# A change to a kernel

A Trainium2 kernel in raw Bass. Each change is traced through the code before it is run; then its result is given, and at the end why.

## The inputs

From the reference program:

~~~python
kernel_name = 'mk_gnn_preln_d2_gnn_r32_db7d26'
~~~

The reference program's inputs, by name, type and shape:

~~~text
x: float32 [96, 1024]
src: int32 [1632]
dst: int32 [1632]
edge_type_5: int32 [1632]
edge_type_8: int32 [1632]
L0_gnn_edge_type_weights: float32 [4]
L0_gnn_wq: float32 [1024, 1024]
L0_gnn_bq: float32 [1024]
L0_gnn_wk: float32 [1024, 1024]
L0_gnn_bk: float32 [1024]
L0_gnn_wv: float32 [1024, 1024]
L0_gnn_bv: float32 [1024]
L0_gnn_wiq: float32 [1024, 1024]
L0_gnn_biq: float32 [1024]
L0_gnn_wik: float32 [1024, 1024]
L0_gnn_bik: float32 [1024]
L0_gnn_wiv: float32 [1024, 1024]
L0_gnn_biv: float32 [1024]
L0_gnn_wo: float32 [1024, 1024]
L0_gnn_bo: float32 [1024]
L1_gnn_weight: float32 [8, 1024, 1024]
L1_gnn_root: float32 [1024, 1024]
L1_gnn_bias: float32 [1024]
L1_gnn_w_gate: float32 [2048, 1024]
L1_gnn_b_gate: float32 [1024]
~~~

## The kernel

This version passes the check below.

~~~python
from contextlib import ExitStack
import numpy as np
import concourse.bass as bass
from concourse import mybir
F32 = mybir.dt.float32
F32R = mybir.dt.float32r
F16 = mybir.dt.float16
I32 = mybir.dt.int32
ALU = mybir.AluOpType
ACT = mybir.ActivationFunctionType
AX = mybir.AxisListType
P = 128
LN_EPS = 1e-5
NO_EDGE = -1e30
WQ, WK, WIQ, WIK, WV, WIV, WO, ROOT, REL0 = range(9)
RELATIONS = 8
WG_X, WG_U = REL0 + RELATIONS, REL0 + RELATIONS + 1
PIECES = 4
SEQUENCE = [WQ, WK, WIQ, WIK, WV, WIV, WO, ROOT, WG_X, *range(REL0, REL0 + RELATIONS), WG_U]
KINDS = [0, 2, 1, 3]
KINDS_WIV = [0, 1, 2, 3]
SLOTS = 10
PACK = 2048
def kind_of(n):
    return (KINDS_WIV if SEQUENCE[n // PIECES] == WIV else KINDS)[n % PIECES]
def transfers(n):
    if n == 0:
        return [slice(0, P)]
    return [slice(j, P, 4) for j in range(4)]
def landed(n):
    return 16 * sum(len(transfers(i)) for i in range(n % SLOTS, n + 1, SLOTS))
B_Q, B_K, B_IQ, B_IK, B_V, B_IV, B_O, B_U, B_Z = range(9)
TAKEN = [WQ, WK, WIQ, WIK, WV, WIV, WO, REL0 + RELATIONS - 1]
def gnn_kernel(nc, x, weights, biases, edge_columns, edge_rows, type_weights, out):
    N, D = x.shape
    C = D // P
    HALF = D // 2
    CH = C // 2
    R = RELATIONS
    HEADS = 16
    HD = D // HEADS
    HH = HEADS // 2
    HQ = HH // 2
    EP = edge_columns.shape[0]
    EC = edge_columns.shape[1] // 4
    E = EP * EC
    BANK_CHUNKS = EC // 4
    SCALE = float(HD) ** -0.5
    N_PIECES = PIECES * len(SEQUENCE)
    TW = N * CH
    NB = biases.shape[0]
    assert D == 1024 and N % 32 == 0 and N <= P and EC == 16 and EP <= P
    assert weights.shape[0] == N_PIECES
    assert E < PACK and R == 8
    with ExitStack() as ctx:
        def sb(name, shape, dt=F32):
            return ctx.enter_context(nc.sbuf_tensor(name, shape, dt))
        def sem(name):
            return ctx.enter_context(nc.semaphore(name))
        raw = sb("raw", [P, SLOTS, CH * HALF])
        x_sb = sb("x_sb", [N, D])
        rows = sb("rows", [N, D])
        v2 = sb("v2", [P, D])
        out_rows = sb("out_rows", [N, D])
        hT = sb("hT", [P, C * N])
        qT = sb("qT", [P, C * N])
        kT = sb("kT", [P, C * N])
        q2T = sb("q2T", [P, C * N])
        k2T = sb("k2T", [P, C * N])
        xT = sb("xT", [P, C * N])
        uT = sb("uT", [P, C * N])
        gateT = sb("gateT", [P, C * N])
        baseT = sb("baseT", [P, C * N])
        outT = sb("outT", [P, C * N])
        mean = sb("mean", [P, C, R * N])
        centredT, squareT, h2T = qT, q2T, kT
        chunk_sum = k2T[:, 0:4 * N].rearrange("p (t n) -> p t n", n=N)
        x1_diag, x1_scale = k2T[0:N, 4 * N:5 * N], k2T[:, 5 * N:6 * N]
        inv_width = sb("inv_width", [P, HD])
        rT = uT
        scale_diag, scale_all = k2T[0:N, 0:N], k2T[:, N:2 * N]
        attn = sb("attn", [N, HEADS * N])
        attnT = sb("attnT", [N, HEADS * N])
        msgs = [sb(f"msgs_{s}", [N, D], F32R) for s in ("high", "low")]
        counts = sb("counts", [N, R * N], F32R)
        per_count = sb("per_count", [P, R * N])
        packed = sb("packed", [N, TW], I32)
        packed_low = sb("packed_low", [N, TW], I32)
        packed_high = sb("packed_high", [N, TW], I32)
        bias_rows = sb("bias_rows", [NB * C, P])
        bias_cols = sb("bias_cols", [P, NB * C])
        ident = sb("ident", [P, P])
        ones = sb("ones", [P, P], F32R)
        pow_args = sb("pow_args", [N, 2])
        stats = sb("stats", [N, 2, 6])
        ones_f = sb("ones_f", [N, P])
        moments = sb("moments", [N, 4])
        row_max = sb("row_max", [N, HEADS])
        row_sum = sb("row_sum", [N, HEADS])
        row_inv = sb("row_inv", [N, HEADS])
        edge_i = sb("edge_i", [EP, 4 * EC], I32)
        edge_f = sb("edge_f", [EP, 4 * EC])
        edge_tmp = sb("edge_tmp", [EP, 8 * EC])
        key_mul = sb("key_mul", [2, EP], F16)
        node_iota = sb("node_iota", [EP, TW], F16)
        src_hot = sb("src_hot", [EP, EC, N], F16)
        dst_hot = sb("dst_hot", [EP, EC, N], F16)
        base_i = sb("base_i", [EP, EC], I32)
        tw_in = sb("tw_in", [N, 4])
        tw = sb("tw", [N, 16])
        mask = sb("mask", [N, N])
        mask_t = sb("mask_t", [N, 4, N])
        code_i = sb("code_i", [N, N], I32)
        code_f = sb("code_f", [N, N])
        code_m = sb("code_m", [N, 2, N])
        row_i = mean[0:2, :, :].rearrange("p c n -> p (c n)").bitcast(I32)[:, 0:E]
        row_h = out_rows[0:2, :].bitcast(F16)[:, 0:E]
        iota_i = per_count[0:EP, 0:TW].bitcast(I32)
        same_key = v2[0:EP, :].bitcast(F16)[:, 0:EC * EP].rearrange("p (c e) -> p c e", e=EP)
        rel_hot = mean[0:EP, :, :].rearrange("p c n -> p (c n)").bitcast(F16)[:, 0:EC * TW]\
            .rearrange("p (e n) -> p e n", n=TW)
        acc = [ctx.enter_context(nc.psum_tensor(f"acc{i}", [P, 2, HALF], F32)) for i in range(2)]
        turn = ctx.enter_context(nc.psum_tensor("turn", [P, 2, HALF], F32))
        side = ctx.enter_context(nc.psum_tensor("side", [P, 2, HALF], F32))
        x_landed = [sem(f"x_landed{b}") for b in range(2)]
        bias_landed = sem("bias_landed")
        rows_landed = sem("rows_landed")
        edges_landed = sem("edges_landed")
        types_landed = sem("types_landed")
        raw_landed = [sem(f"raw_landed{s}") for s in range(SLOTS)]
        out_landed = sem("out_landed")
        piece_used = sem("piece_used")
        consts_ready = sem("consts_ready")
        vec = sem("vec")
        pool = sem("pool")
        x_turned = sem("x_turned")
        x_biased = sem("x_biased")
        bias_turned = sem("bias_turned")
        bias_ready = sem("bias_ready")
        moments_ready = sem("moments_ready")
        scale_ready = sem("scale_ready")
        diag_ready = sem("diag_ready")
        scale_shown = sem("scale_shown")
        scale_taken = sem("scale_taken")
        h_scaled = sem("h_scaled")
        normed = sem("normed")
        h_turned = sem("h_turned")
        h_ready = sem("h_ready")
        taken = sem("taken")
        edges_ready = sem("edges_ready")
        row_ready = sem("row_ready")
        iota_made = sem("iota_made")
        iota_ready = sem("iota_ready")
        keys_shown = sem("keys_shown")
        keys_compared = sem("keys_compared")
        same_masked = sem("same_masked")
        dup_found = sem("dup_found")
        code_ready = sem("code_ready")
        src_hot_ready = sem("src_hot_ready")
        dst_equal = sem("dst_equal")
        dst_hot_ready = sem("dst_hot_ready")
        rel_hot_ready = sem("rel_hot_ready")
        codes_shown = sem("codes_shown")
        codes_taken = sem("codes_taken")
        code_decoded = sem("code_decoded")
        type_w_ready = sem("type_w_ready")
        soft = sem("soft")
        mask_ready = sem("mask_ready")
        counted = sem("counted")
        counts_split = sem("counts_split")
        counts_taken = sem("counts_taken")
        totals_shown = sem("totals_shown")
        totals_taken = sem("totals_taken")
        per_count_ready = sem("per_count_ready")
        scores_shown = sem("scores_shown")
        scores_taken = sem("scores_taken")
        max_ready = sem("max_ready")
        shifted = sem("shifted")
        exp_ready = sem("exp_ready")
        inv_ready = sem("inv_ready")
        probs_ready = sem("probs_ready")
        attn_turned = sem("attn_turned")
        v2_turned = sem("v2_turned")
        v2_ready = sem("v2_ready")
        mixed = sem("mixed")
        mix_ready = sem("mix_ready")
        rows_turned = sem("rows_turned")
        chunks_summed = sem("chunks_summed")
        mean_shown = sem("mean_shown")
        centred = sem("centred")
        r_ready = sem("r_ready")
        squared = sem("squared")
        squares_summed = sem("squares_summed")
        var_shown = sem("var_shown")
        var_ready = sem("var_ready")
        x1_diag_ready = sem("x1_diag_ready")
        x1_scale_shown = sem("x1_scale_shown")
        h2_ready = sem("h2_ready")
        root_taken = sem("root_taken")
        msgs_high = sem("msgs_high")
        msgs_low = sem("msgs_low")
        sums_shown = sem("sums_shown")
        mean_ready = sem("mean_ready")
        sums_taken = sem("sums_taken")
        mean_later = sem("mean_later")
        tanh_ready = sem("tanh_ready")
        gate_ready = sem("gate_ready")
        z_taken = sem("z_taken")
        z_shown = sem("z_shown")
        out_made = sem("out_made")
        out_turned = sem("out_turned")
        out_ready = sem("out_ready")
        out_first = sem("out_first")
        out_last = sem("out_last")
        def edges(k):
            return edge_f[:, k * EC:(k + 1) * EC]
        src_f, dst_f, type5_f, type8_f = (edges(k) for k in range(4))
        tmp = [edge_tmp[:, k * EC:(k + 1) * EC] for k in range(8)]
        key_f, rel_key_f, code_e, base_f, dup_f, zero_f, rel_step_f, upper_f = tmp
        def first_piece(m):
            return PIECES * SEQUENCE.index(m)
        def done_at(m, b):
            return first_piece(m) + (2 + 2 * b if m == WIV else 3 + b)
        def taken_at(m, b):
            return 2 * TAKEN.index(m) + b + 1
        def bank(t, b):
            return t[:, b, 0:TW]
        def half(t, b):
            return t[:, b * TW:(b + 1) * TW]
        def cols(t, b):
            return t[:, b * HALF:(b + 1) * HALF]
        def fourth(t, q):
            return t[:, q * D // 4:(q + 1) * D // 4]
        def h_turn(q):
            return (turn, acc[1])[q // 2][:, q % 2, 0:2 * N]
        def by_chunk(ap):
            return ap.rearrange("p (c n) -> p c n", n=N)
        def bias_of(m, b):
            at = m * C + b * CH
            return bias_cols[:, at:at + CH].rearrange("p (c a) -> p c a", a=1).to_broadcast([P, CH, N])
        block = ctx.enter_context(nc.Block())
        @block.sync
        def _(sp):
            def fetch(n):
                where = PIECES * SEQUENCE[n // PIECES] + kind_of(n)
                if n >= SLOTS:
                    sp.wait_ge(piece_used, n - SLOTS + 1)
                for part in transfers(n):
                    sp.dma_start(raw[part, n % SLOTS, :], weights[where, part]).then_inc(raw_landed[n % SLOTS], 16)
            sp.dma_start(cols(x_sb, 0), cols(x, 0)).then_inc(x_landed[0], 16)
            for n in range(N_PIECES):
                fetch(n)
            sp.wait_ge(out_first, 2)
            sp.dma_start(cols(out, 0), cols(out_rows, 0)).then_inc(out_landed, 16)
            sp.wait_ge(out_last, 1)
            sp.dma_start(out[:, D - P:D], out_rows[:, D - P:D]).then_inc(out_landed, 16)
            sp.wait_ge(out_landed, 48)
        @block.gpsimd
        def _(gp):
            own = [0]
            def step(ins):
                own[0] += 1
                ins.then_inc(pool, 1)
                gp.wait_ge(pool, own[0])
            step(gp.memset(ident[:, :], 0.0))
            gp.affine_select(out=ident[:, :], in_=ident[:, :], compare_op=ALU.not_equal, fill=1.0, base=0,
                             pattern=[[-1, P]], channel_multiplier=1).then_inc(consts_ready, 1)
            gp.memset(ones[:, :].bitcast(F32), 1.0).then_inc(consts_ready, 1)
            gp.memset(ones_f[:, :], 1.0).then_inc(consts_ready, 1)
            gp.memset(inv_width[:, :], 1.0 / D).then_inc(consts_ready, 1)
            gp.memset(pow_args[:, 0:1], LN_EPS).then_inc(consts_ready, 1)
            gp.memset(pow_args[:, 1:2], -0.5).then_inc(consts_ready, 1)
            gp.iota(iota_i, [[1, TW]], base=0, channel_multiplier=0).then_inc(iota_made, 1)
            gp.wait_ge(consts_ready, 6)
            def inverse_root():
                gp.tensor_tensor(moments[:, 3:4], moments[:, 2:3], pow_args[:, 1:2],
                                 ALU.pow).then_inc(scale_ready, 1)
            gp.wait_ge(moments_ready, 1)
            step(gp.tensor_tensor(moments[:, 2:3], moments[:, 1:2], pow_args[:, 0:1], ALU.add))
            inverse_root()
            step(gp.memset(key_mul[:, :], 1.0))
            gp.memset(key_mul[0:1, :], float(N)).then_inc(edges_ready, 1)
            gp.wait_ge(edges_landed, 16)
            step(gp.tensor_copy(edge_f[:, :], edge_i[:, :]))
            step(gp.tensor_scalar(zero_f, src_f, float(N), None, ALU.mult))
            gp.tensor_tensor(key_f, zero_f, dst_f, ALU.add).then_inc(edges_ready, 1)
            step(gp.tensor_scalar(upper_f, type8_f, float(R // 2), float(R // 2), ALU.is_ge, ALU.mult))
            gp.tensor_scalar(rel_step_f, upper_f, (PACK - 1) / (R // 2), 1.0, ALU.mult, ALU.add).then_inc(edges_ready, 1)
            step(gp.tensor_tensor(dup_f, type8_f, upper_f, ALU.subtract))
            step(gp.tensor_scalar(dup_f, dup_f, float(N), None, ALU.mult))
            gp.tensor_tensor(rel_key_f, dup_f, dst_f, ALU.add).then_inc(edges_ready, 1)
            step(gp.tensor_scalar(zero_f, type5_f, 0.0, 4.0, ALU.is_equal, ALU.mult))
            step(gp.tensor_tensor(code_e, type5_f, zero_f, ALU.add))
            step(gp.iota(base_i[:, :], [[8, EC]], base=8, channel_multiplier=0))
            step(gp.tensor_copy(base_f, base_i[:, :]))
            step(gp.tensor_tensor(code_e, code_e, base_f, ALU.add))
            gp.wait_ge(keys_compared, 4)
            gp.affine_select(out=same_key[:, :, :], in_=same_key[:, :, :], compare_op=ALU.is_gt, fill=0.0,
                             base=0, pattern=[[0, EC], [1, EP]], channel_multiplier=-1).then_inc(same_masked, 1)
            gp.wait_ge(dup_found, 1)
            step(gp.tensor_scalar(zero_f, dup_f, 0.0, None, ALU.is_equal))
            gp.tensor_tensor(code_e, code_e, zero_f, ALU.mult).then_inc(code_ready, 1)
            gp.wait_ge(code_decoded, 1)
            gp.wait_ge(type_w_ready, 1)
            step(gp.tensor_scalar(code_m[:, 0, :], code_f[:, :], 0.0, 4.0, ALU.is_equal, ALU.mult))
            step(gp.tensor_tensor(code_m[:, 1, :], code_m[:, 0, :], ident[0:N, 0:N], ALU.mult))
            step(gp.tensor_tensor(code_m[:, 0, :], code_f[:, :], code_m[:, 1, :], ALU.add))
            gp.tensor_scalar(mask[:, :], code_m[:, 0, :], 0.0, NO_EDGE, ALU.is_equal, ALU.mult).then_inc(pool, 1)
            for k in range(4):
                gp.tensor_scalar(mask_t[:, k, :], code_m[:, 0, :], float(k + 1), tw[:, 12 + k:13 + k],
                                 ALU.is_equal, ALU.mult).then_inc(pool, 1)
            own[0] += 5
            gp.wait_ge(pool, own[0])
            for k in range(3):
                step(gp.tensor_tensor(mask[:, :], mask[:, :], mask_t[:, k, :], ALU.add))
            gp.tensor_tensor(mask[:, :], mask[:, :], mask_t[:, 3, :], ALU.add).then_inc(mask_ready, 1)
            gp.wait_ge(var_ready, 1)
            inverse_root()
            gp.wait_ge(per_count_ready, 4)
            for c in range(C):
                gp.wait_ge(sums_taken, c + 1)
                gp.tensor_tensor(mean[:, c, TW:2 * TW], mean[:, c, TW:2 * TW], half(per_count, 1),
                                 ALU.mult).then_inc(mean_later, 1)
        @block.scalar
        def _(act):
            act.dma_start(cols(x_sb, 1), cols(x, 1)).then_inc(x_landed[1], 16)
            act.dma_start(bias_rows[:, :], biases.rearrange("m (c p) -> (m c) p", p=P)).then_inc(bias_landed, 16)
            act.dma_start(row_i, edge_rows).then_inc(rows_landed, 16)
            act.dma_start(edge_i[:, :], edge_columns).then_inc(edges_landed, 16)
            act.dma_start(tw_in[:, :], type_weights.to_broadcast([N, 4])).then_inc(types_landed, 16)
            act.wait_ge(bias_turned, 1)
            act.activation(bias_cols[:, :], acc[1][:, 1, 0:NB * C], ACT.Copy).then_inc(bias_ready, 1)
            for q in range(4):
                act.wait_ge(h_turned, q + 1)
                act.activation(rT[:, 2 * q * N:2 * (q + 1) * N], h_turn(q), ACT.Copy).then_inc(h_ready, 1)
            act.wait_ge(rows_landed, 16)
            act.activation(row_h, row_i, ACT.Copy).then_inc(row_ready, 1)
            act.wait_ge(iota_made, 1)
            act.activation(node_iota[:, :], iota_i, ACT.Copy).then_inc(iota_ready, 1)
            act.wait_ge(types_landed, 16)
            act.activation(tw[:, 0:4], tw_in[:, :], ACT.Abs).then_inc(soft, 1)
            act.activation(tw[:, 8:12], tw_in[:, :], ACT.Relu).then_inc(soft, 1)
            act.wait_ge(soft, 2)
            act.activation(tw[:, 4:8], tw[:, 0:4], ACT.Exp, scale=-1.0).then_inc(soft, 1)
            act.wait_ge(soft, 3)
            act.activation(tw[:, 0:4], tw[:, 4:8], ACT.Ln, bias=1.0).then_inc(soft, 1)
            def exponentials(h):
                act.wait_ge(shifted, h + 1)
                span = attn[:, h * HH * N:(h + 1) * HH * N]
                act.activation(span, span, ACT.Exp).then_inc(exp_ready, 1)
            def take_v2(b):
                act.wait_ge(v2_turned, b + 1)
                act.activation(cols(v2, b)[0:N, :], acc[0][0:N, b, :], ACT.Copy).then_inc(v2_ready, 1)
            def take_mix(b):
                act.wait_ge(mixed, b + 1)
                act.activation(half(hT, b), bank(turn, b), ACT.Copy).then_inc(mix_ready, 1)
            exponentials(0)
            exponentials(1)
            take_v2(0)
            take_mix(0)
            take_v2(1)
            take_mix(1)
            for b in range(2):
                act.wait_ge(centred, b + 1)
                act.activation(half(hT, b), half(centredT, b), ACT.Relu).then_inc(r_ready, 1)
            for b in range(2):
                act.activation(half(squareT, b), half(centredT, b), ACT.Square).then_inc(squared, 1)
            act.wait_ge(counts_split, 1)
            act.activation(half(counts, 0), packed_low[:, :], ACT.Copy).then_inc(counts_taken, 1)
            act.wait_ge(counts_split, 2)
            act.activation(half(counts, 1), packed_high[:, :], ACT.Copy, scale=1.0 / PACK).then_inc(counts_taken, 1)
            act.wait_ge(totals_shown, 1)
            act.activation(per_count[:, :].rearrange("p (b n) -> p b n", b=2), side[:, :, 0:TW],
                           ACT.Copy).then_inc(totals_taken, 1)
            for b in range(2):
                act.wait_ge(rows_turned, b + 1)
                act.activation(cols(msgs[0], b), turn[0:N, b, :], ACT.Copy).then_inc(msgs_high, 1)
            for c in range(C):
                act.wait_ge(sums_shown, 2 * c + 2)
                act.activation(mean[:, c, TW:2 * TW], bank((turn, side)[c % 2], 1), ACT.Copy).then_inc(sums_taken, 1)
            for b in range(2):
                act.wait_ge(taken, taken_at(TAKEN[-1], b))
                act.activation(half(gateT, b), half(uT, b), ACT.Tanh).then_inc(tanh_ready, 1)
            act.wait_ge(out_turned, 1)
            act.activation(fourth(out_rows, 0), turn[0:N, 0, 0:D // 4], ACT.Copy).then_inc(out_first, 1)
            act.wait_ge(out_turned, 2)
            act.activation(out_rows[:, HALF:D - P], turn[0:N, 1, 0:3 * P], ACT.Copy).then_inc(out_ready, 1)
            act.wait_ge(out_ready, 1)
            act.dma_start(out[:, HALF:D - P], out_rows[:, HALF:D - P]).then_inc(out_landed, 16)
            act.wait_ge(out_landed, 48)
        @block.vector
        def _(dve):
            own = [0]
            def step(ins):
                own[0] += 1
                ins.then_inc(vec, 1)
                dve.wait_ge(vec, own[0])
            def take(m, b, dst, bias):
                dve.wait_ge(piece_used, done_at(m, b))
                a = acc[1 if SEQUENCE.index(m) % 2 or m >= ROOT else 0]
                dve.tensor_tensor(by_chunk(half(dst, b)), by_chunk(bank(a, b)), bias_of(bias, b),
                                  ALU.add).then_inc(taken, 1)
            def take_both(m, dst, bias):
                for b in range(2):
                    take(m, b, dst, bias)
            def aggregate():
                own[0] += 2
                dve.wait_ge(vec, own[0])
                return dve.bn_aggr(moments[:, 0:2], stats[:, :, :])
            for b in range(2):
                dve.wait_ge(x_landed[b], 16)
                dve.bn_stats(stats[:, b, :], cols(x_sb, b)).then_inc(vec, 1)
            aggregate().then_inc(moments_ready, 1)
            dve.wait_ge(moments_ready, 1)
            for q in range(4):
                dve.tensor_scalar(fourth(rows, q), fourth(x_sb, q), moments[:, 0:1], 0.0,
                                  ALU.subtract, ALU.max).then_inc(normed, 1)
            dve.wait_ge(scale_ready, 1)
            dve.tensor_scalar(scale_diag[:, :], ident[0:N, 0:N], moments[:, 3:4], None,
                              ALU.mult).then_inc(diag_ready, 1)
            dve.wait_ge(bias_ready, 1)
            for b in range(2):
                dve.wait_ge(x_turned, b + 1)
                dve.tensor_tensor(by_chunk(half(xT, b)), by_chunk(bank(side, b)), bias_of(B_O, b),
                                  ALU.add).then_inc(x_biased, 1)
            def compare_keys(r):
                dve.wait_ge(keys_shown, r + 1)
                if r == 0:
                    dve.wait_ge(edges_ready, 2)
                shown = (turn, side)[r]
                for b in range(2):
                    c = (2 * r + b) * BANK_CHUNKS
                    key = key_f[:, c:c + BANK_CHUNKS].rearrange("p (c a) -> p c a", a=1)
                    dve.tensor_tensor(same_key[:, c:c + BANK_CHUNKS, :],
                                      shown[0:EP, b, 0:BANK_CHUNKS * EP].rearrange("p (c e) -> p c e", e=EP),
                                      key.to_broadcast([EP, BANK_CHUNKS, EP]),
                                      ALU.is_equal).then_inc(keys_compared, 1)
            def one_hot(dst, node, done):
                dve.tensor_tensor(dst[:, :, :],
                                  node_iota[:, 0:N].rearrange("p (a n) -> p a n", a=1).to_broadcast([EP, EC, N]),
                                  node.rearrange("p (c a) -> p c a", a=1).to_broadcast([EP, EC, N]),
                                  ALU.is_equal).then_inc(done, 1)
            compare_keys(0)
            compare_keys(1)
            dve.wait_ge(scale_shown, 1)
            dve.tensor_copy(scale_all[:, :], acc[1][:, 0, 0:N]).then_inc(scale_taken, 1)
            dve.wait_ge(scale_taken, 1)
            scale_of_chunks = scale_all[:, :].rearrange("p (a n) -> p a n", a=1).to_broadcast([P, CH, N])
            dve.wait_ge(h_ready, 4)
            for b in range(2):
                dve.tensor_tensor(by_chunk(half(hT, b)), by_chunk(half(rT, b)), scale_of_chunks,
                                  ALU.mult).then_inc(h_scaled, 1)
            def take_scaled(m, b, dst, bias):
                dve.wait_ge(piece_used, done_at(m, b))
                step(dve.tensor_tensor(by_chunk(half(dst, b)), by_chunk(bank(acc[0], b)), scale_of_chunks, ALU.mult))
                dve.tensor_tensor(by_chunk(half(dst, b)), by_chunk(half(dst, b)), bias_of(bias, b),
                                  ALU.add).then_inc(taken, 1)
            dve.wait_ge(iota_ready, 1)
            one_hot(src_hot, src_f, src_hot_ready)
            one_hot(dst_hot, dst_f, dst_equal)
            take_scaled(WQ, 0, qT, B_Q)
            dve.wait_ge(same_masked, 1)
            dve.tensor_reduce(dup_f, same_key[:, :, :], AX.X, ALU.max).then_inc(dup_found, 1)
            take_scaled(WQ, 1, qT, B_Q)
            dve.wait_ge(code_ready, 1)
            dve.wait_ge(dst_equal, 1)
            dve.tensor_tensor(dst_hot[:, :, :], dst_hot[:, :, :],
                              code_e.rearrange("p (c a) -> p c a", a=1).to_broadcast([EP, EC, N]),
                              ALU.mult).then_inc(dst_hot_ready, 1)
            take_both(WK, kT, B_K)
            def take_codes(r):
                dve.wait_ge(codes_shown, r + 1)
                dve.tensor_reduce(code_m[:, r, :],
                                  (side, turn)[r][0:N, :, 0:TW].rearrange("p b (c d) -> p d b c", d=N), AX.XY,
                                  ALU.max).then_inc(codes_taken, 1)
            def rel_one_hot(c):
                dve.tensor_scalar(rel_hot[:, c, :], node_iota[:, :], rel_key_f[:, c:c + 1], rel_step_f[:, c:c + 1],
                                  ALU.is_equal, ALU.mult).then_inc(rel_hot_ready, 1)
            take_codes(0)
            take_codes(1)
            dve.wait_ge(codes_taken, 2)
            step(dve.tensor_tensor(code_i[:, :], code_m[:, 0, :], code_m[:, 1, :], ALU.max))
            step(dve.tensor_scalar(code_i[:, :], code_i[:, :], 7, None, ALU.bitwise_and))
            dve.tensor_copy(code_f[:, :], code_i[:, :]).then_inc(code_decoded, 1)
            dve.wait_ge(soft, 4)
            dve.tensor_tensor(tw[:, 12:16], tw[:, 0:4], tw[:, 8:12], ALU.add).then_inc(type_w_ready, 1)
            dve.wait_ge(edges_ready, 4)
            for c in range(EC // 2):
                rel_one_hot(c)
            take_both(WIQ, q2T, B_IQ)
            for c in range(EC // 2, EC):
                rel_one_hot(c)
            take_both(WIK, k2T, B_IK)
            def head_rows(h):
                return attn[:, h * HH * N:(h + 1) * HH * N].rearrange("p (j m) -> p j m", m=N)
            def spread(t, h):
                return t[:, h * HH:(h + 1) * HH].rearrange("p (j a) -> p j a", a=1).to_broadcast([N, HH, N])
            def take_scores(h):
                dve.wait_ge(scores_shown, h + 1)
                for b in range(2):
                    at = (2 * h + b) * HQ * N
                    dve.scalar_tensor_tensor(
                        out=attn[:, at:at + HQ * N].rearrange("p (j m) -> p j m", m=N),
                        in0=(side, turn)[h][0:N, b, 0:HQ * N].rearrange("p (j m) -> p j m", m=N), scalar=SCALE,
                        in1=mask[:, :].rearrange("p (a m) -> p a m", a=1).to_broadcast([N, HQ, N]),
                        op0=ALU.mult, op1=ALU.add).then_inc(scores_taken, 1)
                dve.wait_ge(scores_taken, 2 * h + 2)
                dve.tensor_reduce(row_max[:, h * HH:(h + 1) * HH], head_rows(h), AX.X,
                                  ALU.max).then_inc(max_ready, 1)
                dve.wait_ge(max_ready, h + 1)
                dve.tensor_tensor(head_rows(h), head_rows(h), spread(row_max, h),
                                  ALU.subtract).then_inc(shifted, 1)
            def divide_by_sums(h):
                dve.wait_ge(exp_ready, h + 1)
                span = slice(h * HH, (h + 1) * HH)
                step(dve.tensor_reduce(row_sum[:, span], head_rows(h), AX.X, ALU.add))
                dve.reciprocal(row_inv[:, span], row_sum[:, span]).then_inc(inv_ready, 1)
                dve.wait_ge(inv_ready, h + 1)
                dve.tensor_tensor(head_rows(h), head_rows(h), spread(row_inv, h), ALU.mult).then_inc(probs_ready, 1)
            dve.wait_ge(mask_ready, 1)
            take_scores(0)
            take_scores(1)
            take(WV, 0, qT, B_V)
            divide_by_sums(0)
            take(WV, 1, qT, B_V)
            divide_by_sums(1)
            def squares(t, i, j):
                return t[32 * i:32 * (i + 1), :].rearrange("p (j m) -> p j m", m=N)[:, :, 32 * j:32 * (j + 1)]
            dve.wait_ge(probs_ready, 2)
            for i in range(N // 32):
                for j in range(N // 32):
                    dve.transpose(squares(attnT, j, i), squares(attn, i, j)).then_inc(attn_turned, 1)
                    if i == 1 and j == 0:
                        take(WIV, 0, kT, B_IV)
            take(WIV, 1, kT, B_IV)
            def sum_chunks(to, src, done):
                dve.tensor_reduce(chunk_sum[:, to, :], src.rearrange("p (c n) -> p n c", n=N), AX.X,
                                  ALU.add).then_inc(done, 1)
            sum_chunks(0, xT, vec)
            own[0] += 1
            for b in range(2):
                dve.wait_ge(piece_used, done_at(WO, b))
                if b == 0:
                    sum_chunks(1, bank(acc[0], b), vec)
                    own[0] += 1
                    dve.wait_ge(vec, own[0])
                    dve.tensor_tensor(chunk_sum[:, 0, :], chunk_sum[:, 0, :], chunk_sum[:, 1, :],
                                      ALU.add).then_inc(chunks_summed, 1)
                else:
                    sum_chunks(2, bank(acc[0], b), chunks_summed)
                dve.tensor_tensor(half(xT, b), bank(acc[0], b), half(xT, b), ALU.add).then_inc(taken, 1)
            dve.wait_ge(taken, taken_at(WO, 1))
            dve.wait_ge(mean_shown, 1)
            for b in range(2):
                dve.tensor_tensor(by_chunk(half(centredT, b)), by_chunk(half(xT, b)),
                                  turn[:, 0, 0:N].rearrange("p (a n) -> p a n", a=1).to_broadcast([P, CH, N]),
                                  ALU.subtract).then_inc(centred, 1)
            dve.wait_ge(squared, 2)
            sum_chunks(3, squareT, squares_summed)
            dve.wait_ge(counted, EC)
            step(dve.tensor_copy(packed[:, :], side[0:N, 0, 0:TW]))
            dve.tensor_scalar(packed_low[:, :], packed[:, :], PACK - 1, None, ALU.bitwise_and).then_inc(counts_split, 1)
            dve.wait_ge(counts_split, 1)
            dve.tensor_tensor(packed_high[:, :], packed[:, :], packed_low[:, :], ALU.subtract).then_inc(counts_split, 1)
            dve.wait_ge(var_shown, 1)
            dve.tensor_scalar(moments[:, 2:3], turn[0:N, 1, 0:1], LN_EPS, None, ALU.add).then_inc(var_ready, 1)
            dve.wait_ge(scale_ready, 2)
            dve.tensor_scalar(x1_diag[:, :], ident[0:N, 0:N], moments[:, 3:4], None,
                              ALU.mult).then_inc(x1_diag_ready, 1)
            dve.wait_ge(x1_scale_shown, 1)
            step(dve.tensor_copy(x1_scale[:, :], turn[:, 1, 0:N]))
            x1_scales = x1_scale[:, :].rearrange("p (a n) -> p a n", a=1).to_broadcast([P, CH, N])
            dve.wait_ge(r_ready, 2)
            for b in range(2):
                dve.tensor_tensor(by_chunk(half(h2T, b)), by_chunk(half(hT, b)), x1_scales,
                                  ALU.mult).then_inc(h2_ready, 1)
            dve.wait_ge(totals_taken, 1)
            step(dve.tensor_scalar(per_count[:, :], per_count[:, :], 1.0, None, ALU.max))
            def invert_counts(q):
                span = per_count[:, q * 2 * N:(q + 1) * 2 * N]
                dve.reciprocal(span, span).then_inc(per_count_ready, 1)
            def take_root(b):
                dve.wait_ge(piece_used, done_at(ROOT, b))
                step(dve.tensor_tensor(by_chunk(half(uT, b)), by_chunk(bank(acc[1], b)), x1_scales, ALU.mult))
                dve.tensor_tensor(by_chunk(half(uT, b)), by_chunk(half(uT, b)), bias_of(B_U, b),
                                  ALU.add).then_inc(root_taken, 1)
            invert_counts(0)
            for b in range(2):
                dve.wait_ge(msgs_high, b + 1)
                dve.tensor_tensor(cols(msgs[1], b), turn[0:N, b, :], cols(msgs[0], b).bitcast(F32),
                                  ALU.subtract).then_inc(msgs_low, 1)
            take_root(0)
            invert_counts(1)
            take_root(1)
            dve.wait_ge(per_count_ready, 2)
            def take_sums(c):
                dve.wait_ge(sums_shown, 2 * c + 1)
                dve.tensor_tensor(mean[:, c, 0:TW], bank((turn, side)[c % 2], 0), half(per_count, 0),
                                  ALU.mult).then_inc(mean_ready, 1)
            for c in range(C):
                take_sums(c)
            invert_counts(2)
            invert_counts(3)
            for b in range(2):
                dve.wait_ge(piece_used, done_at(WG_X, b))
                dve.tensor_tensor(by_chunk(half(outT, b)), by_chunk(bank(acc[0], b)), bias_of(B_Z, b),
                                  ALU.add).then_inc(z_taken, 1)
            for b in range(2):
                dve.tensor_tensor(half(baseT, b), half(xT, b), half(h2T, b), ALU.add).then_inc(vec, 1)
            own[0] += 2
            dve.wait_ge(root_taken, 2)
            for b in range(2):
                dve.wait_ge(piece_used, done_at(TAKEN[-1], b))
                dve.tensor_tensor(half(uT, b), bank(acc[1], b), half(uT, b), ALU.add).then_inc(taken, 1)
            dve.wait_ge(z_taken, 2)
            for b in range(2):
                dve.wait_ge(tanh_ready, b + 1)
                step(dve.tensor_tensor(half(gateT, b), half(gateT, b), half(h2T, b), ALU.subtract))
                step(dve.tensor_tensor(half(outT, b), half(gateT, b), half(outT, b), ALU.mult))
                step(dve.tensor_tensor(half(baseT, b), half(baseT, b), half(outT, b), ALU.add))
            def make_out(z, first, chunks):
                span = slice(first * N, (first + chunks) * N)
                step(dve.tensor_tensor(outT[:, span], z, gateT[:, span], ALU.mult))
                dve.tensor_tensor(outT[:, span], outT[:, span], baseT[:, span], ALU.add).then_inc(out_made, 1)
            dve.wait_ge(piece_used, done_at(WG_U, 0))
            make_out(bank(acc[0], 0), 0, CH)
            dve.wait_ge(z_shown, 1)
            make_out(acc[0][:, 1, 0:2 * N], CH, 2)
            dve.wait_ge(z_shown, 2)
            make_out(side[:, 0, 0:N], CH + 2, 1)
            dve.wait_ge(z_shown, 3)
            make_out(side[:, 1, 0:N], CH + 3, 1)
            dve.wait_ge(out_turned, 1)
            dve.tensor_copy(fourth(out_rows, 1), acc[1][0:N, 1, 0:D // 4]).then_inc(out_first, 1)
            dve.wait_ge(out_turned, 3)
            dve.tensor_copy(out_rows[:, D - P:D], acc[1][0:N, 0, 0:P]).then_inc(out_last, 1)
        @block.tensor
        def _(pe):
            def piece(n, moving, a, opens=True, closes=True):
                s, kind = n % SLOTS, kind_of(n)
                b, k0 = kind // 2, CH * (kind % 2)
                pe.wait_ge(raw_landed[s], landed(n))
                for c in range(CH):
                    for k in range(CH):
                        for g in range(2):
                            at = k * HALF + c * P + g * HD
                            mm = pe.matmul(a[g * HD:(g + 1) * HD, b, c * N:(c + 1) * N], raw[:, s, at:at + HD],
                                           moving(k0 + k), start=opens and k0 == 0 and c == 0 and k == 0,
                                           stop=closes and k0 > 0 and c == CH - 1 and k == CH - 1)
                mm.then_inc(piece_used, 1)
            def of(t):
                return lambda k: t[:, k * N:(k + 1) * N]
            def turn_rows(dst, b, src, done):
                for c in range(CH):
                    t = pe.transpose(dst[:, b, c * N:(c + 1) * N],
                                     src[:, (b * CH + c) * P:(b * CH + c + 1) * P], ident[0:N, 0:N])
                t.then_inc(done, 1)
            def turn_columns(dst, b, src, done):
                for c in range(CH):
                    t = pe.transpose(dst[0:N, b, c * P:(c + 1) * P],
                                     src[:, (b * CH + c) * N:(b * CH + c + 1) * N], ident[:, :])
                t.then_inc(done, 1)
            def show_keys(r):
                if r == 0:
                    pe.wait_ge(edges_ready, 1)
                    pe.wait_ge(row_ready, 1)
                else:
                    pe.wait_ge(x_biased, 2)
                w = BANK_CHUNKS * EP
                for b in range(2):
                    mm = pe.matmul((turn, side)[r][0:EP, b, 0:w], key_mul[:, :],
                                   row_h[:, (2 * r + b) * w:(2 * r + b + 1) * w], start=True, stop=True)
                mm.then_inc(keys_shown, 1)
            def show_codes(r):
                if r == 0:
                    pe.wait_ge(keys_compared, 4)
                    pe.wait_ge(src_hot_ready, 1)
                    pe.wait_ge(dst_hot_ready, 1)
                for j in range(EC // 2):
                    c = r * EC // 2 + j
                    mm = pe.matmul((side, turn)[r][0:N, j // CH, (j % CH) * N:(j % CH + 1) * N], src_hot[:, c, :],
                                   dst_hot[:, c, :], start=True, stop=True)
                mm.then_inc(codes_shown, 1)
            def count(c):
                if c == 0:
                    pe.wait_ge(rel_hot_ready, EC)
                pe.matmul(side[0:N, 0, 0:TW], src_hot[:, c, :], rel_hot[:, c, :], start=c == 0,
                          stop=c == EC - 1).then_inc(counted, 1)
            def show_scores(h):
                pe.wait_ge(taken, taken_at(WIK, h))
                if h == 0:
                    pe.wait_ge(codes_taken, 2)
                for j in range(HQ):
                    for odd in range(2):
                        rows_ = slice(odd * HD, (odd + 1) * HD)
                        at = slice((h * HQ + j) * N, (h * HQ + j + 1) * N)
                        mm = pe.matmul((side, turn)[h][0:N, odd, j * N:(j + 1) * N], q2T[rows_, at], k2T[rows_, at],
                                       start=True, stop=True)
                mm.then_inc(scores_shown, 1)
            def turn_v2(b):
                pe.wait_ge(taken, taken_at(WIV, b))
                turn_columns(acc[0], b, kT, v2_turned)
            def mix_values(h):
                pe.wait_ge(v2_ready, h + 1)
                if h == 0:
                    pe.wait_ge(scores_taken, 4)
                    pe.wait_ge(attn_turned, 9)
                for j in range(HQ):
                    for odd in range(2):
                        head = h * HH + 2 * j + odd
                        at = (h * HH + odd * HQ + j) * N
                        mm = pe.matmul(turn[odd * HD:(odd + 1) * HD, h, j * N:(j + 1) * N],
                                       v2[0:N, head * HD:(head + 1) * HD], attnT[:, at:at + N],
                                       start=True, stop=True)
                mm.then_inc(mixed, 1)
            pe.wait_ge(consts_ready, 1)
            for b in range(2):
                pe.wait_ge(x_landed[b], 16)
                turn_rows(side, b, x_sb, x_turned)
            pe.wait_ge(bias_landed, 16)
            pe.transpose(acc[1][:, 1, 0:NB * C], bias_rows[:, :], ident[0:NB * C, 0:NB * C]).then_inc(bias_turned, 1)
            for q in range(4):
                pe.wait_ge(normed, q + 1)
                if q == 3:
                    pe.wait_ge(bias_ready, 1)
                for c in range(2):
                    t = pe.transpose(h_turn(q)[:, c * N:(c + 1) * N], rows[:, (2 * q + c) * P:(2 * q + c + 1) * P],
                                     ident[0:N, 0:N])
                t.then_inc(h_turned, 1)
            n = first_piece(WQ)
            pe.wait_ge(h_ready, 2)
            piece(n, of(rT), acc[0])
            show_keys(0)
            show_keys(1)
            pe.wait_ge(diag_ready, 1)
            pe.wait_ge(h_ready, 4)
            pe.matmul(acc[1][:, 0, 0:N], ones_f[:, :], scale_diag[:, :], start=True, stop=True).then_inc(scale_shown, 1)
            piece(n + 1, of(rT), acc[0])
            piece(n + 2, of(rT), acc[0])
            piece(n + 3, of(rT), acc[0])
            n = first_piece(WK)
            pe.wait_ge(h_scaled, 2)
            pe.wait_ge(scale_taken, 1)
            for j in range(PIECES):
                piece(n + j, of(hT), acc[1])
            show_codes(0)
            show_codes(1)
            n = first_piece(WIQ)
            pe.wait_ge(taken, taken_at(WQ, 0))
            piece(n, of(qT), acc[0])
            pe.wait_ge(taken, taken_at(WQ, 1))
            piece(n + 1, of(qT), acc[0])
            piece(n + 2, of(qT), acc[0])
            piece(n + 3, of(qT), acc[0])
            n = first_piece(WIK)
            pe.wait_ge(taken, taken_at(WK, 0))
            piece(n, of(kT), acc[1])
            pe.wait_ge(taken, taken_at(WK, 1))
            piece(n + 1, of(kT), acc[1])
            piece(n + 2, of(kT), acc[1])
            piece(n + 3, of(kT), acc[1])
            n = first_piece(WV)
            pe.wait_ge(taken, taken_at(WIQ, 1))
            piece(n, of(hT), acc[0])
            show_scores(0)
            show_scores(1)
            piece(n + 1, of(hT), acc[0])
            piece(n + 2, of(hT), acc[0])
            piece(n + 3, of(hT), acc[0])
            n = first_piece(WIV)
            pe.wait_ge(taken, taken_at(WV, 0))
            piece(n, of(qT), acc[1])
            pe.wait_ge(taken, taken_at(WV, 1))
            piece(n + 1, of(qT), acc[1])
            piece(n + 2, of(qT), acc[1])
            turn_v2(0)
            piece(n + 3, of(qT), acc[1])
            mix_values(0)
            turn_v2(1)
            n = first_piece(WO)
            pe.wait_ge(mix_ready, 1)
            piece(n, of(hT), acc[0])
            mix_values(1)
            piece(n + 1, of(hT), acc[0])
            pe.wait_ge(mix_ready, 2)
            piece(n + 2, of(hT), acc[0])
            piece(n + 3, of(hT), acc[0])
            def average(to, part, first, last):
                for g in range(2):
                    mm = pe.matmul(to[g * HD:(g + 1) * HD, :], inv_width[:, :], chunk_sum[:, part, :], start=first,
                                   stop=last)
                return mm
            pe.wait_ge(chunks_summed, 1)
            average(turn[:, 0, 0:N], 0, True, False)
            for c in range(3):
                count(c)
            pe.wait_ge(chunks_summed, 2)
            average(turn[:, 0, 0:N], 2, False, True).then_inc(mean_shown, 1)
            for c in range(3, EC):
                count(c)
            def sum_messages(c):
                if c == 0:
                    pe.wait_ge(msgs_low, 2)
                    pe.wait_ge(counts_taken, 2)
                elif c == 1:
                    pe.wait_ge(totals_taken, 1)
                for s in range(2):
                    for b in range(2):
                        if c >= 2 and s == 0:
                            pe.wait_ge((mean_ready, sums_taken)[b], c - 1)
                        mm = pe.matmul(bank((turn, side)[c % 2], b), msgs[s][:, c * P:(c + 1) * P], half(counts, b),
                                       start=s == 0, stop=s == 1)
                        if s == 1:
                            mm.then_inc(sums_shown, 1)
            n = first_piece(ROOT)
            pe.wait_ge(r_ready, 1)
            piece(n, of(hT), acc[1])
            pe.wait_ge(squares_summed, 1)
            pe.matmul(turn[0:N, 1, 0:1], chunk_sum[:, 3, :], inv_width[:, 0:1], start=True,
                      stop=True).then_inc(var_shown, 1)
            piece(n + 1, of(hT), acc[1])
            pe.wait_ge(x1_diag_ready, 1)
            pe.matmul(turn[:, 1, 0:N], ones_f[:, :], x1_diag[:, :], start=True, stop=True).then_inc(x1_scale_shown, 1)
            pe.wait_ge(counts_taken, 2)
            for b in range(2):
                mm = pe.matmul(bank(side, b), ones[0:N, :], half(counts, b), start=True, stop=True)
            mm.then_inc(totals_shown, 1)
            pe.wait_ge(r_ready, 2)
            piece(n + 2, of(hT), acc[1])
            for b in range(2):
                pe.wait_ge(h2_ready, b + 1)
                turn_columns(turn, b, h2T, rows_turned)
            piece(n + 3, of(hT), acc[1])
            n = first_piece(WG_X)
            for j in range(PIECES):
                piece(n + j, of(h2T), acc[0])
                if j == 1:
                    for c in range(C):
                        sum_messages(c)
            def of_mean(r):
                return lambda k: mean[:, k, r * N:(r + 1) * N]
            for r in range(R):
                n = first_piece(REL0 + r)
                for j in range(PIECES):
                    if r == 0 and j < 2:
                        pe.wait_ge(root_taken, j + 1)
                    if r == 0 and j % 2 == 0:
                        pe.wait_ge(mean_ready, CH if j == 0 else C)
                    if r == R // 2 and j % 2 == 0:
                        pe.wait_ge(mean_later, CH if j == 0 else C)
                    piece(n + j, of_mean(r), acc[1], opens=r == 0, closes=r == R - 1)
            def gate_piece(n):
                s, kind = n % SLOTS, kind_of(n)
                b, k0 = kind // 2, CH * (kind % 2)
                pe.wait_ge(raw_landed[s], landed(n))
                for c in range(CH):
                    alone = b == 1 and c >= 2
                    z = side[:, c - 2, 0:N] if alone else acc[0][:, b, c * N:(c + 1) * N]
                    for k in range(CH):
                        for g in range(2):
                            at = k * HALF + c * P + g * HD
                            mm = pe.matmul(z[g * HD:(g + 1) * HD, :], raw[:, s, at:at + HD], of(uT)(k0 + k),
                                           start=k0 == 0 and k == 0 and (c == 0 or alone),
                                           stop=k0 > 0 and k == CH - 1 and (alone or c == (CH - 1, 1)[b]))
                    if b == 1 and k0 > 0 and c > 0:
                        mm.then_inc(z_shown, 1)
                if not (b == 1 and k0 > 0):
                    mm.then_inc(piece_used, 1)
            n = first_piece(WG_U)
            for j in range(PIECES):
                if j % 2 == 0:
                    pe.wait_ge(taken, taken_at(TAKEN[-1], j // 2))
                if j < 2:
                    pe.wait_ge(z_taken, j + 1)
                gate_piece(n + j)
            pe.wait_ge(out_made, 1)
            for c in range(CH):
                t = pe.transpose((turn[0:N, 0, :], acc[1][0:N, 1, :])[c // 2][:, (c % 2) * P:(c % 2 + 1) * P],
                                 outT[:, c * N:(c + 1) * N], ident[:, :])
            t.then_inc(out_turned, 1)
            pe.wait_ge(out_made, 3)
            for c in range(3):
                t = pe.transpose(turn[0:N, 1, c * P:(c + 1) * P], outT[:, (CH + c) * N:(CH + c + 1) * N], ident[:, :])
            t.then_inc(out_turned, 1)
            pe.wait_ge(out_made, 4)
            pe.transpose(acc[1][0:N, 0, 0:P], outT[:, (C - 1) * N:C * N], ident[:, :]).then_inc(out_turned, 1)
def kernel(**inputs):
    import concourse.bacc as _bacc
    from concourse.bass_utils import run_bass_kernel_spmd as _run
    a = {k: np.asarray(v) for k, v in inputs.items()}
    gate = a["L1_gnn_w_gate"]
    D = gate.shape[1]
    mats = [a[f"L0_gnn_{n}"].T for n in ("wq", "wk", "wiq", "wik", "wv", "wiv", "wo")]
    mats += [a["L1_gnn_root"], *a["L1_gnn_weight"], gate[D:], gate[:D]]
    w = np.stack(mats).reshape(len(mats), 2, D // P // 2, P, 2, D // 2)
    w = w.transpose(0, 4, 1, 3, 2, 5).reshape(len(mats) * PIECES, P, -1)
    names = ["L0_gnn_bq", "L0_gnn_bk", "L0_gnn_biq", "L0_gnn_bik", "L0_gnn_bv", "L0_gnn_biv", "L0_gnn_bo",
             "L1_gnn_bias", "L1_gnn_b_gate"]
    E = a["src"].shape[0]
    chunks = 16
    edge_columns = np.concatenate([a[n].reshape(chunks, E // chunks).T
                                   for n in ("src", "dst", "edge_type_5", "edge_type_8")], axis=1)
    arrays = {
        "x": a["x"],
        "weights": w,
        "biases": np.stack([a[n] for n in names]),
        "edge_columns": edge_columns,
        "edge_rows": np.stack([a["src"], a["dst"]]),
        "type_weights": a["L0_gnn_edge_type_weights"].reshape(1, -1),
    }
    arrays = {f"in_{k}": np.ascontiguousarray(v) for k, v in arrays.items()}
    nc = _bacc.Bacc("TRN2", target_bir_lowering=False, num_devices=1)
    args = [nc.dram_tensor(k, v.shape, mybir.dt.from_np(v.dtype), kind="ExternalInput").ap()
            for k, v in arrays.items()]
    out = nc.dram_tensor("out", a["x"].shape, F32, kind="ExternalOutput").ap()
    gnn_kernel(nc, *args, out)
    r = _run(nc, [arrays], core_ids=[0])
    return r.results[0]["out"]
~~~

## The check

Each version is built for the chip and then run in the instruction-level simulator with its race detector on. The run must end, and the outputs must be finite and agree with the reference within bounds. A version can fail by a data race, a semaphore race, a deadlock, NaN or inf, wrong values, a read of memory that it has not written, or a refusal by the build. The simulator fills memory that was never written with NaN and refuses most reads of bytes that still belong to an earlier tile.

## Change 1, to the kernel above

~~~diff
--- before.py
+++ after.py
@@ -101,7 +101,8 @@
         edge_i = sb("edge_i", [EP, 4 * EC], I32)
         edge_f = sb("edge_f", [EP, 4 * EC])
         edge_tmp = sb("edge_tmp", [EP, 8 * EC])
-        key_mul = sb("key_mul", [2, EP], F16)
+        KEY_ROWS = 3 * 32 + 2
+        key_mul = sb("key_mul", [KEY_ROWS, EP], F16)
         node_iota = sb("node_iota", [EP, TW], F16)
         src_hot = sb("src_hot", [EP, EC, N], F16)
         dst_hot = sb("dst_hot", [EP, EC, N], F16)
@@ -113,8 +114,8 @@
         code_i = sb("code_i", [N, N], I32)
         code_f = sb("code_f", [N, N])
         code_m = sb("code_m", [N, 2, N])
-        row_i = mean[0:2, :, :].rearrange("p c n -> p (c n)").bitcast(I32)[:, 0:E]
-        row_h = out_rows[0:2, :].bitcast(F16)[:, 0:E]
+        row_i = mean[0:KEY_ROWS, :, :].rearrange("p c n -> p (c n)").bitcast(I32)[:, 0:E // 4]
+        row_h = gateT[0:KEY_ROWS, :].bitcast(F16)[:, 0:E // 4]
         iota_i = per_count[0:EP, 0:TW].bitcast(I32)
         same_key = v2[0:EP, :].bitcast(F16)[:, 0:EC * EP].rearrange("p (c e) -> p c e", e=EP)
         rel_hot = mean[0:EP, :, :].rearrange("p c n -> p (c n)").bitcast(F16)[:, 0:EC * TW]\
@@ -149,6 +150,7 @@
         taken = sem("taken")
         edges_ready = sem("edges_ready")
         row_ready = sem("row_ready")
+        rows_cleared = sem("rows_cleared")
         iota_made = sem("iota_made")
         iota_ready = sem("iota_ready")
         keys_shown = sem("keys_shown")
@@ -262,6 +264,7 @@
                 own[0] += 1
                 ins.then_inc(pool, 1)
                 gp.wait_ge(pool, own[0])
+            gp.memset(row_i, 0).then_inc(rows_cleared, 1)
             step(gp.memset(ident[:, :], 0.0))
             gp.affine_select(out=ident[:, :], in_=ident[:, :], compare_op=ALU.not_equal, fill=1.0, base=0,
                              pattern=[[-1, P]], channel_multiplier=1).then_inc(consts_ready, 1)
@@ -279,6 +282,8 @@
             step(gp.tensor_tensor(moments[:, 2:3], moments[:, 1:2], pow_args[:, 0:1], ALU.add))
             inverse_root()
             step(gp.memset(key_mul[:, :], 1.0))
+            for q in range(1, 4):
+                step(gp.memset(key_mul[32 * q:32 * q + 1, :], float(N)))
             gp.memset(key_mul[0:1, :], float(N)).then_inc(edges_ready, 1)
             gp.wait_ge(edges_landed, 16)
             step(gp.tensor_copy(edge_f[:, :], edge_i[:, :]))
@@ -325,15 +330,18 @@
         def _(act):
             act.dma_start(cols(x_sb, 1), cols(x, 1)).then_inc(x_landed[1], 16)
             act.dma_start(bias_rows[:, :], biases.rearrange("m (c p) -> (m c) p", p=P)).then_inc(bias_landed, 16)
-            act.dma_start(row_i, edge_rows).then_inc(rows_landed, 16)
             act.dma_start(edge_i[:, :], edge_columns).then_inc(edges_landed, 16)
+            act.wait_ge(rows_cleared, 1)
+            for k in range(2):
+                act.dma_start(row_i[k:KEY_ROWS:32, :],
+                              edge_rows[k:k + 1, :].rearrange("a (q e) -> (a q) e", q=4)).then_inc(rows_landed, 16)
             act.dma_start(tw_in[:, :], type_weights.to_broadcast([N, 4])).then_inc(types_landed, 16)
             act.wait_ge(bias_turned, 1)
             act.activation(bias_cols[:, :], acc[1][:, 1, 0:NB * C], ACT.Copy).then_inc(bias_ready, 1)
             for q in range(4):
                 act.wait_ge(h_turned, q + 1)
                 act.activation(rT[:, 2 * q * N:2 * (q + 1) * N], h_turn(q), ACT.Copy).then_inc(h_ready, 1)
-            act.wait_ge(rows_landed, 16)
+            act.wait_ge(rows_landed, 32)
             act.activation(row_h, row_i, ACT.Copy).then_inc(row_ready, 1)
             act.wait_ge(iota_made, 1)
             act.activation(node_iota[:, :], iota_i, ACT.Copy).then_inc(iota_ready, 1)
@@ -666,10 +674,10 @@
                     pe.wait_ge(row_ready, 1)
                 else:
                     pe.wait_ge(x_biased, 2)
-                w = BANK_CHUNKS * EP
                 for b in range(2):
-                    mm = pe.matmul((turn, side)[r][0:EP, b, 0:w], key_mul[:, :],
-                                   row_h[:, (2 * r + b) * w:(2 * r + b + 1) * w], start=True, stop=True)
+                    at = 32 * (2 * r + b)
+                    mm = pe.matmul((turn, side)[r][0:EP, b, 0:BANK_CHUNKS * EP], key_mul[at:at + 2, :],
+                                   row_h[at:at + 2, :], start=True, stop=True)
                 mm.then_inc(keys_shown, 1)
             def show_codes(r):
                 if r == 0:
~~~

### Trace

1. Hunks in order.
 - `key_mul` grows from 2 to `KEY_ROWS` = 98 partitions of F16.
 - `row_i` becomes 98 partitions of `mean`, `E // 4` wide. `row_h` moves from `out_rows` to `gateT`, 98 partitions, `E // 4` wide.
 - A semaphore `rows_cleared` is added.
 - Pool gains `gp.memset(row_i, 0)` first in its stream.
 - Pool gains three one-row memsets of `key_mul` at 32, 64 and 96.
 - ACT drops the single `row_i` DMA, waits `rows_cleared`, issues two strided DMAs, and waits `rows_landed` at 32.
 - `show_keys` slices operands by partition (`at` = 0, 32, 64, 96) in place of columns.

2. Shapes. `pe.wait_ge(attn_turned, 9)` with `(N // 32)` squared transposes gives N = 96, so TW = 384. `E < PACK` with E = 16·EP gives EP ≤ 127. `E // 4` = 4·EP = `BANK_CHUNKS * EP`, exactly the old `w`, at most 508 columns. `gateT` holds 768 fp32, or 1536 F16, per partition; `mean` holds 6144 words. Both have P = 128 partitions, so 98 fit; `out_rows` with N = 96 would not have held them. `key_mul` keeps EP·2 bytes per partition, and the Bass page of the Trainium skill says that the allocator reserves those bytes on all 128 partitions whatever the partition count, so space does not grow.

3. Do the DMAs put the right quarter on the right partition? For k = 0, `row_i[0:98:32, :]` names 0, 32, 64, 96; for k = 1, `row_i[1:98:32, :]` names 1, 33, 65, 97. Each has four rows, by rounding up: (98-0)/32 and (97)/32 both give 4. The kernel's weight transfers already slice `slice(j, P, 4)`, where j = 3 needs the same rounding to reach partition 127. The source `edge_rows[k:k+1, :].rearrange("a (q e) -> (a q) e", q=4)` is four contiguous rows of 4·EP. A size-1 `a` of stride E merges with `q` of stride E/4. Quarter q of row k lands at 32q + k. The partition step is in dim 0, where a DMA takes its partition. No dtype cast occurs provided the rows are int32, as the old DMA on the same queue required too.

4. Does the matmul see the same numbers? Old: bank (r, b) used columns (2r+b)·w of rows 0 and 1, with stationary rows N and 1. New: partition `at` = 32(2r+b) holds src quarter 2r+b, and `at+1` holds dst. `key_mul[at]` must be 96 and `key_mul[at+1]` must be 1. The memsets: all 1.0, then rows 32, 64, 96 to N, then row 0 to N. At r=0, b=0: rows 0,1 = 96,1. At r=0, b=1: rows 32,33. At r=1, b=1: rows 96,97, the last of 98. The key src·96+dst is unchanged, and the chunk comparison `c = (2 * r + b) * BANK_CHUNKS` still matches quarter 2r+b.

5. Is `key_mul` finished when PE reads it? Each of the first four memsets goes through `step`, which waits for `pool` before the next. The last increments `edges_ready` to 1, which PE awaits in `show_keys(0)`. Nothing overlapping is unordered between Pool's cores. `own[0]` grows by three inside `step`, so later `gp.wait_ge(pool, own[0])` values remain consistent, including the `own[0] += 5` place.

6. Is any byte read unwritten? ACT now reads all 98 partitions of `row_i`, of which DMAs fill only eight. `gp.memset(row_i, 0)` covers exactly the same AP, so 90 rows hold zero. `act.activation(row_h, row_i, ACT.Copy)` then writes zeros there, and PE reads only two rows per quadrant.

7. Could memset and DMA race? `act.wait_ge(rows_cleared, 1)` precedes both `dma_start` calls on the same issuing engine, and the memset carries the increment on completion. The two DMAs write disjoint partitions. They share `rows_landed`, which the DMA page warns about for intermediate counts; the only wait is 32, the full total of both, so it can pass only when both have landed.

8. Can the new ACT wait block anything? The memset is Pool's first instruction with no wait ahead of it. The DMA for `tw_in` is delayed, and nothing upstream of Pool's memset depends on it. No cycle.

9. Who else touches the aliased memory? `mean` is next written as `rel_hot` by DVE, after `compare_keys` waited `keys_shown` 2. That followed `row_ready`, which followed ACT's waits on `rows_landed` and `rows_cleared`; memset, DMA and read are all ordered before. The whole `gateT` is next written by ACT's Tanh, which waits `taken_at(TAKEN[-1], b)`. DVE's `taken` chain comes long after `keys_shown` 2, so PE's reads are over. No earlier user of `gateT` appears. `out_rows` simply loses an early user.

10. Are the new operands legal for PE? Both operands of each matmul start at the same partition, 0, 32, 64 or 96, with K = 2. The TensorE page allows the row tile at 0/32/64/96, with the row taken from the SBUF start. Output starts at partition 0 with EP partitions. The kernel already uses row starts 0 and 64 in `show_scores`; 32 and 96 are new. Whether the builder's own check admits 96 cannot be seen in the printed lines; the page's rule admits it. The Pool memsets of one partition at 32, 64 and 96 stay inside one quadrant. The compute memset and activation step one partition in dim 0.

11. Do different row tiles collide in PSUM? The PSUM page warns that two row tiles must not write one bank together. The four matmuls go to `turn` bank 0, `turn` bank 1, `side` bank 0, `side` bank 1: one row tile per bank. The matmuls before (`piece` into `acc[0]`) and after (`acc[1]`) use other banks. Only the second matmul of a pair increments `keys_shown`, and the TensorE page states that matmuls complete in program order across tiles, so the count covers both.

12. Other waits on the touched banks: r = 0 writes `turn` after `pe.wait_ge(h_ready, 2)`, which covers the h turns in `turn`; r = 1 keeps `x_biased` 2 for `side`. Both are unchanged.

13. Weighing. Placement, key values, ordering and initialisation all close. The riskiest new access is the matmul on `key_mul[96:98]` and `row_h[96:98]`; its data is closed by the `gp.memset(key_mul[32 * q:32 * q + 1, :], float(N))` steps and `act.wait_ge(rows_landed, 32)`, and its legality by the 0/32/64/96 rule. The residual doubt is a builder refusal at partition 96. The forecast is that the version passes.

Verdict before the run: it passes the check (chance of passing: 77 in 100).

### Result

The version passed the check. It also gave the right result on a Trainium2 chip.

## Why change 1 passed

A near version failed with a data race:

~~~text
RaceCondition: Serialization hazard (Pool instruction with Q7 core 0 writing SBUF partitions 32-47 then Pool instruction with Q7 core 2 writing SBUF partitions 32-47): the earlier instruction is Pool instruction #19 and engine Pool is only synchronized with Pool instructions through #17 when the current instruction issues; two Q7 cores both reading, or both writing, the same 16 SBUF partitions at the same time can corrupt data and hang the Pool engine (seen on trn2 hardware). Make the Pool engine wait for the earlier instruction's completion before it issues the current one.
Earlier instruction:
[cut]
~~~

From that version to this one:

~~~diff
--- before.py
+++ after.py
@@ -283,7 +283,7 @@
             inverse_root()
             step(gp.memset(key_mul[:, :], 1.0))
-            for q in range(4):
-                ins = gp.memset(key_mul[32 * q:32 * q + 1, :], float(N))
-            ins.then_inc(edges_ready, 1)
+            for q in range(1, 4):
+                step(gp.memset(key_mul[32 * q:32 * q + 1, :], float(N)))
+            gp.memset(key_mul[0:1, :], float(N)).then_inc(edges_ready, 1)
             gp.wait_ge(edges_landed, 16)
             step(gp.tensor_copy(edge_f[:, :], edge_i[:, :]))
~~~

The place most easily broken is the set of new one-row memsets. In a Pool compute instruction the Q7 cores count from the operand's start partition, so `key_mul[32 * q:32 * q + 1, :]` at q = 1 is core 0 writing partition 32. An instruction starting at partition 0 serves partitions 32-47 with core 2. The GPSIMD page states that consecutive Pool instructions are no barrier between cores; the message adds that two cores must not both write the same 16 partitions at once.

The near version left its loop memsets unwaited: `ins.then_inc(edges_ready, 1)` signals other engines, and Pool does not wait on it. The message names neither line, but the code fixes both. The core 0 writer of 32-47 is the q = 1 memset, the only Pool instruction that starts at partition 32. The core 2 writer must start at partition 0, and the only such instruction that Pool issues after that memset and before its next wait on `pool` is the copy in `step(gp.tensor_copy(edge_f[:, :], edge_i[:, :]))`.

Here `step(gp.memset(key_mul[32 * q:32 * q + 1, :], float(N)))` waits on `pool` after each offset memset. The last one, `key_mul[0:1, :]`, has no wait, but starts at 0: core 0 writes partition 0, and the copy's core 0 covers 0-15 as well, so one core handles those rows in order. The memsets before the loop are ordered too, since `step(gp.memset(key_mul[:, :], 1.0))` waits.

The trace in hindsight. Step 5 decided it, by naming the `step` waits and that "Nothing overlapping is unordered between Pool's cores". It did not give the start-partition rule, nor say why the unwaited `key_mul[0:1, :]` memset is safe beside the following `tensor_copy`; the conclusion holds. The recounts agree: 98 rows zeroed, 8 of them then filled by DMA, 90 left zero, quarters at 0, 32, 64 and 96. Step 10 left the builder's treatment of start 96 open; the pass and the chip run settle that it is accepted and gives the right result.

To carry over. When one-partition Pool writes at starts such as 32, 64 or 96 are added, check that Pool itself waits for each, or drains, before a later instruction starting at another partition writes the same 16 partitions, since cores count from the operand's start; a signal to other engines is no such wait.
